# Start-up and tail rework of the raw two-layer fp32r kernel: small loads on the GpSimd queue, per-chunk x semaphores, rescheduled splits, reordered last steps and a split final output chunk

A Trainium2 kernel in raw Bass, reviewed for correctness before it was run.

## The reference

~~~python
import numpy as np
import jax
import jax.numpy as jnp
def _softmax(x, axis=-1):
    return jax.nn.softmax(x, axis=axis)
def _gelu(x):
    return jax.nn.gelu(x, approximate=True)
def _silu(x):
    return jax.nn.silu(x)
def _sigmoid(x):
    return jax.nn.sigmoid(x)
def _layernorm(x, axis=-1, eps=1e-05):
    m = jnp.mean(x, axis=axis, keepdims=True)
    v = jnp.var(x, axis=axis, keepdims=True)
    return (x - m) / jnp.sqrt(v + eps)
def _scatter_add(tgt, idx, src, axis=0):
    return tgt.at[idx].add(src)
def _segment_sum(src, seg, n):
    return jax.ops.segment_sum(src, seg, n)
kernel_name = 'mk_cond_resid_d2_seqx_r4_8e3c13'
def setup_inputs(seed: int=0):
    np.random.seed(seed)
    _w = jnp.asarray
    def _rec_inputs():
        import jax
        import jax.numpy as jnp
        _rk = jax.random.key(seed)
        x = -0.000125 + 0.9999 * jax.random.normal(jax.random.fold_in(_rk, 1), (2, 1024, 256), jnp.float32)
        _lenS = 1024 - jax.random.randint(jax.random.fold_in(_rk, 7), (2,), 0, max(1, 1024 // 4) + 1, jnp.int32)
        _lenS2 = 1024 - jax.random.randint(jax.random.fold_in(_rk, 8), (2,), 0, max(1, 1024 // 4) + 1, jnp.int32)
        itok_B_0_7 = jax.random.randint(jax.random.fold_in(_rk, 11), (2,), 0, 8, jnp.int32)
        return (x, itok_B_0_7)
    x, itok_B_0_7 = _rec_inputs()
    def _L0_cond_setup():
        import jax, jax.numpy as jnp
        import numpy as np
        IN, HID, OUT, PART, E = (256, 1024, 256, 64, 8)
        B, N = (16, 512)
        key = jax.random.key(seed)
        ks = jax.random.split(key, 8)
        s1 = 1.0 / np.sqrt(IN)
        s2 = 1.0 / np.sqrt(HID)
        return {'x': jax.random.normal(ks[0], (B, N, IN), dtype=jnp.float32), 'indices': jax.random.randint(ks[1], (B,), 0, E, dtype=jnp.int64), 'W1': jax.random.uniform(ks[2], (IN, HID), jnp.float32, -s1, s1), 'b1': jax.random.uniform(ks[3], (HID,), jnp.float32, -s1, s1), 'W2': jax.random.uniform(ks[4], (HID, OUT - PART), jnp.float32, -s2, s2), 'b2': jax.random.uniform(ks[5], (OUT - PART,), jnp.float32, -s2, s2), 'We': jax.random.uniform(ks[6], (E, HID, PART), jnp.float32, -s2, s2), 'be': jax.random.uniform(ks[7], (E, PART), jnp.float32, -s2, s2)}
    _L0_cond_all = _L0_cond_setup()
    _L0_cond_in = {k: v for k, v in _L0_cond_all.items() if k in ('W1', 'b1', 'W2', 'b2', 'We', 'be')}
    del _L0_cond_all
    def _L1_cond_setup():
        import jax, jax.numpy as jnp
        import numpy as np
        S, O, H = (8, 256, 256)
        B, N = (32, 128)
        key = jax.random.key(seed)
        k1, k2, k3, k4 = jax.random.split(key, 4)
        x = jax.random.normal(k1, (B, N, H), dtype=jnp.float32)
        subject_id = jax.random.randint(k2, (B,), 0, S)
        wbound = jnp.sqrt(2.0 / 6.0) * jnp.sqrt(3.0 / H)
        weight = jax.random.uniform(k3, (S, O, H), minval=-wbound, maxval=wbound, dtype=jnp.float32)
        bbound = 1.0 / jnp.sqrt(H)
        bias = jax.random.uniform(k4, (S, O), minval=-bbound, maxval=bbound, dtype=jnp.float32)
        return {'x': x, 'subject_id': subject_id, 'weight': weight, 'bias': bias}
    _L1_cond_all = _L1_cond_setup()
    _L1_cond_in = {k: v for k, v in _L1_cond_all.items() if k in ('weight', 'bias')}
    del _L1_cond_all
    return {'x': x, 'itok_B_0_7': itok_B_0_7, 'L0_cond_W1': _L0_cond_in['W1'], 'L0_cond_b1': _L0_cond_in['b1'], 'L0_cond_W2': _L0_cond_in['W2'], 'L0_cond_b2': _L0_cond_in['b2'], 'L0_cond_We': _L0_cond_in['We'], 'L0_cond_be': _L0_cond_in['be'], 'L1_cond_weight': _L1_cond_in['weight'], 'L1_cond_bias': _L1_cond_in['bias']}
def reference(x, itok_B_0_7, L0_cond_W1, L0_cond_b1, L0_cond_W2, L0_cond_b2, L0_cond_We, L0_cond_be, L1_cond_weight, L1_cond_bias):
    import jax
    import jax.numpy as jnp
    def _L0_cond_ref(x, indices, W1, b1, W2, b2, We, be):
        import jax, jax.numpy as jnp
        import numpy as np
        IN, HID, OUT, PART, E = (256, 1024, 256, 64, 8)
        B, N = (16, 512)
        h = jax.nn.gelu(jnp.einsum('bni,ih->bnh', x, W1) + b1, approximate=False)
        shared_x = jnp.einsum('bnh,ho->bno', h, W2) + b2
        We_sel = We[indices]
        be_sel = be[indices]
        expert_x = jnp.einsum('bnh,bhp->bnp', h, We_sel) + be_sel[:, None, :]
        return jnp.concatenate([shared_x, expert_x], axis=-1)
    def _L1_cond_ref(x, subject_id, weight, bias):
        import jax, jax.numpy as jnp
        import numpy as np
        S, O, H = (8, 256, 256)
        B, N = (32, 128)
        W = weight[subject_id]
        b = bias[subject_id]
        y = jnp.einsum('bnh,boh->bno', x, W) + b[:, None, :]
        return y
    x = x + _L0_cond_ref(x, itok_B_0_7, L0_cond_W1, L0_cond_b1, L0_cond_W2, L0_cond_b2, L0_cond_We, L0_cond_be)
    x = x + _L1_cond_ref(x, itok_B_0_7, L1_cond_weight, L1_cond_bias)
    return x
_drawn_inputs = setup_inputs
def setup_inputs(seed=0):
    import zlib
    import numpy as np
    out = dict(_drawn_inputs(seed))
    spreads = {}
    factors = {'L0_cond_b1': 4.805, 'L0_cond_b2': 3.632, 'L0_cond_be': 6.346}
    for name, (base, spread) in spreads.items():
        noise = np.random.default_rng([zlib.crc32(name.encode()), seed]).standard_normal(out[name].shape)
        drawn = base * np.exp(spread * noise) if base else spread * noise
        out[name] = jnp.asarray(drawn.astype(out[name].dtype))
    for name, factor in factors.items():
        out[name] = (out[name] * factor).astype(out[name].dtype)
    return out
~~~

## The kernel before

This version passed the check below.

~~~python
from contextlib import ExitStack
import concourse.bass as bass
from concourse import mybir
F32 = mybir.dt.float32
F32R = mybir.dt.float32r
I32 = mybir.dt.int32
ACT = mybir.ActivationFunctionType
ALU = mybir.AluOpType
P = 128
TOK = 512
A_BANKS = 4
H_SLOTS = 5
LAG = 3
WARM = 7
def two_layer_kernel(nc, xT, idx, w1, b1, w2, expert_w, expert_b, out):
    NT, _, KI, _ = xT.shape
    _, NJ, _, _ = w1.shape
    B = idx.shape[1]
    E = expert_w.shape[0]
    SH = w2.shape[2]
    D = KI * P
    PART = D - SH
    OC = D // P
    TPB = NT // B
    STEPS = NT * NJ
    W1_PIECES = [(0, 1), (1, 2), (2, 4), (4, 6), (6, 8)]
    V_PIECES = [(0, 2), (2, 4), (4, 8)]
    def piece_of(pieces, j):
        return next(n for n, (lo, hi) in enumerate(pieces) if lo <= j < hi)
    with ExitStack() as ctx:
        def sb(name, shape, dt=F32):
            return ctx.enter_context(nc.sbuf_tensor(name, shape, dt))
        def sem(name):
            return ctx.enter_context(nc.semaphore(name))
        x_raw = sb("x_raw", [P, NT, KI, TOK])
        x_hi = sb("x_hi", [P, NT, KI, TOK], F32R)
        x_lo = sb("x_lo", [P, NT, KI, TOK], F32R)
        w1_raw = sb("w1_raw", [P, NJ, KI, P])
        w1_hi = sb("w1_hi", [P, NJ, KI, P], F32R)
        w1_lo = sb("w1_lo", [P, NJ, KI, P], F32R)
        w2_raw = sb("w2_raw", [P, NJ, SH])
        ex_raw = sb("ex_raw", [P, B, NJ * PART + KI * D])
        v_hi = sb("v_hi", [P, B, NJ, D], F32R)
        v_lo = sb("v_lo", [P, B, NJ, D], F32R)
        l1_hi = sb("l1_hi", [P, B, KI, D], F32R)
        l1_lo = sb("l1_lo", [P, B, KI, D], F32R)
        b1_col = sb("b1_col", [P, NJ])
        eb_col = sb("eb_col", [P, B, 2 * KI])
        idx_sb = sb("idx_sb", [1, B], I32)
        h_full = sb("h_full", [P, H_SLOTS, TOK])
        h_hi = sb("h_hi", [P, H_SLOTS, TOK], F32R)
        h_lo = sb("h_lo", [P, H_SLOTS, TOK], F32R)
        x1_full = sb("x1_full", [P, 2, OC, TOK])
        x1_hi = sb("x1_hi", [P, 2, OC, TOK], F32R)
        x1_lo = sb("x1_lo", [P, 2, OC, TOK], F32R)
        o_sb = sb("o_sb", [P, 2, OC, TOK])
        warm = sb("warm", [P, TOK], mybir.dt.bfloat16)
        warm_act = sb("warm_act", [P, 1])
        a_ps = [ctx.enter_context(nc.psum_tensor(f"a_ps{n}", [P, TOK], F32)) for n in range(A_BANKS)]
        y_ps = [ctx.enter_context(nc.psum_tensor(f"y_ps{n}", [P, TOK], F32)) for n in range(OC)]
        z_ps = [ctx.enter_context(nc.psum_tensor(f"z_ps{n}", [P, TOK], F32)) for n in range(OC)]
        idx_in = sem("idx_in")
        b1_in = sem("b1_in")
        w1_in = [sem(f"w1_in{n}") for n in range(len(W1_PIECES))]
        x_in = [[sem(f"x_in{t}_{k}") for k in range(KI)] for t in range(NT)]
        w2_in = [sem(f"w2_in{n}") for n in range(len(V_PIECES))]
        ex_in = [sem(f"ex_in{b}") for b in range(B)]
        eb_in = [sem(f"eb_in{b}") for b in range(B)]
        warm_set = sem("warm_set")
        x_hi_ready = sem("x_hi_ready")
        x_lo_ready = sem("x_lo_ready")
        w1_hi_ready = sem("w1_hi_ready")
        w1_lo_ready = sem("w1_lo_ready")
        v_hi_ready = sem("v_hi_ready")
        v_lo_ready = sem("v_lo_ready")
        l1_hi_ready = sem("l1_hi_ready")
        l1_lo_ready = sem("l1_lo_ready")
        a_done = sem("a_done")
        gelu_done = sem("gelu_done")
        h_ready = sem("h_ready")
        b_done = sem("b_done")
        y_done = sem("y_done")
        x1_ready = sem("x1_ready")
        x1_hi_ready = sem("x1_hi_ready")
        x1_lo_ready = sem("x1_lo_ready")
        z_done = sem("z_done")
        o_ready = sem("o_ready")
        stored = [sem(f"stored{n}") for n in range(2)]
        block = ctx.enter_context(nc.Block())
        @block.sync
        def _(sp):
            def load_w1(n):
                lo, hi = W1_PIECES[n]
                sp.dma_start(w1_raw[:, lo:hi], w1[:, lo:hi]).then_inc(w1_in[n], 16)
            def load_w2(n):
                lo, hi = V_PIECES[n]
                sp.dma_start(w2_raw[:, lo:hi], w2[:, lo:hi]).then_inc(w2_in[n], 16)
            def load_x(t, k):
                sp.dma_start(x_raw[:, t, k], xT[t, :, k]).then_inc(x_in[t][k], 16)
            load_x(0, 0)
            load_w1(0)
            load_x(0, 1)
            load_w1(1)
            sp.dma_start(idx_sb[:], idx).then_inc(idx_in, 16)
            sp.dma_start(b1_col[:], b1).then_inc(b1_in, 16)
            load_w1(2)
            load_w2(0)
            sp.wait_ge(idx_in, 16)
            expert = [sp.value_load(idx_sb[0:1, b:b + 1], min_val=0, max_val=E - 1) for b in range(B)]
            def load_expert(b):
                sp.dma_start(ex_raw[:, b], expert_w[bass.ds(expert[b], 1)].rearrange("e p n -> p (e n)"))\
                    .then_inc(ex_in[b], 16)
                sp.dma_start(eb_col[:, b], expert_b[bass.ds(expert[b], 1)].rearrange("e p n -> p (e n)"))\
                    .then_inc(eb_in[b], 16)
            load_expert(0)
            load_w1(3)
            load_w2(1)
            load_w1(4)
            load_w2(2)
            for t in range(1, NT):
                for k in range(KI):
                    load_x(t, k)
                if t < B:
                    load_expert(t)
            for t in range(NT):
                for c in range(OC):
                    sp.wait_ge(o_ready, OC * t + c + 1)
                    sp.dma_start(out[t, :, c], o_sb[:, t % 2, c]).then_inc(stored[t % 2], 16)
            for n in range(2):
                sp.wait_ge(stored[n], 16 * OC * (NT // 2))
        def w2_of(n):
            lo, hi = V_PIECES[n]
            return w2_raw[:, lo:hi]
        def we_of(b, n):
            lo, hi = V_PIECES[n]
            return ex_raw[:, b, 0:NJ * PART].rearrange("p (j c) -> p j c", j=NJ)[:, lo:hi]
        def l1_of(b):
            return ex_raw[:, b, NJ * PART:].rearrange("p (k c) -> p k c", k=KI)
        @block.scalar
        def _(act):
            def split_x_hi(t):
                for k in range(KI):
                    act.wait_ge(x_in[t][k], 16)
                    nc.scalar.activation(x_hi[:, t, k], x_raw[:, t, k], ACT.Copy).then_inc(x_hi_ready, 1)
            def split_w1_hi(n):
                lo, hi = W1_PIECES[n]
                act.wait_ge(w1_in[n], 16)
                nc.scalar.activation(w1_hi[:, lo:hi], w1_raw[:, lo:hi], ACT.Copy).then_inc(w1_hi_ready, 1)
            def split_v_hi(b, n):
                lo, hi = V_PIECES[n]
                act.wait_ge(w2_in[n], 16)
                nc.scalar.activation(v_hi[:, b, lo:hi, 0:SH], w2_of(n), ACT.Copy).then_inc(v_hi_ready, 1)
                act.wait_ge(ex_in[b], 16)
                nc.scalar.activation(v_hi[:, b, lo:hi, SH:D], we_of(b, n), ACT.Copy).then_inc(v_hi_ready, 1)
            def split_l1_hi(b):
                act.wait_ge(ex_in[b], 16)
                nc.scalar.activation(l1_hi[:, b], l1_of(b), ACT.Copy).then_inc(l1_hi_ready, 1)
            def gelu(s):
                act.wait_ge(a_done, s + 1)
                if s >= H_SLOTS:
                    act.wait_ge(b_done, s - H_SLOTS + 1)
                j = s % NJ
                nc.scalar.activation(h_hi[:, s % H_SLOTS], a_ps[s % A_BANKS][:], ACT.Gelu, bias=b1_col[:, j:j + 1])
                nc.scalar.activation(h_full[:, s % H_SLOTS], a_ps[s % A_BANKS][:], ACT.Gelu,
                                     bias=b1_col[:, j:j + 1]).then_inc(gelu_done, 1)
            def split_x1_hi(t):
                for c in range(OC):
                    act.wait_ge(x1_ready, OC * t + c + 1)
                    if t >= 2:
                        act.wait_ge(z_done, OC * (t - 1))
                    nc.scalar.activation(x1_hi[:, t % 2, c], x1_full[:, t % 2, c], ACT.Copy).then_inc(x1_hi_ready, 1)
            act.wait_ge(warm_set, 2)
            nc.scalar.activation(warm_act[:], warm_act[:], ACT.Gelu)
            split_w1_hi(0)
            split_x_hi(0)
            for n in range(1, 3):
                split_w1_hi(n)
            act.wait_ge(b1_in, 16)
            split_v_hi(0, 0)
            gelu(0)
            split_w1_hi(3)
            split_v_hi(0, 1)
            gelu(1)
            split_w1_hi(4)
            gelu(2)
            split_v_hi(0, 2)
            extra = {4: lambda: split_l1_hi(0), 5: lambda: split_x_hi(1)}
            for n in range(len(V_PIECES)):
                extra[NJ * TPB - 5 + n] = lambda n=n: split_v_hi(1, n)
            extra[NJ * TPB - 2] = lambda: split_l1_hi(1)
            for t in range(2, NT):
                extra[NJ * (t - 1) + 2] = lambda t=t: split_x_hi(t)
            for s in range(3, STEPS):
                if s % NJ == LAG and s > NJ:
                    split_x1_hi(s // NJ - 1)
                gelu(s)
                if s in extra:
                    extra[s]()
            split_x1_hi(NT - 1)
        @block.vector
        def _(dve):
            def split_x_lo(t):
                for k in range(KI):
                    dve.wait_ge(x_hi_ready, KI * t + k + 1)
                    nc.vector.tensor_tensor(x_lo[:, t, k], x_raw[:, t, k], x_hi[:, t, k].bitcast(F32),
                                            ALU.subtract).then_inc(x_lo_ready, 1)
            def split_w1_lo(n):
                lo, hi = W1_PIECES[n]
                dve.wait_ge(w1_hi_ready, n + 1)
                nc.vector.tensor_tensor(w1_lo[:, lo:hi], w1_raw[:, lo:hi], w1_hi[:, lo:hi].bitcast(F32),
                                        ALU.subtract).then_inc(w1_lo_ready, 1)
            def split_v_lo(b, n):
                lo, hi = V_PIECES[n]
                dve.wait_ge(v_hi_ready, 2 * (b * len(V_PIECES) + n) + 1)
                nc.vector.tensor_tensor(v_lo[:, b, lo:hi, 0:SH], w2_of(n),
                                        v_hi[:, b, lo:hi, 0:SH].bitcast(F32), ALU.subtract).then_inc(v_lo_ready, 1)
                dve.wait_ge(v_hi_ready, 2 * (b * len(V_PIECES) + n) + 2)
                nc.vector.tensor_tensor(v_lo[:, b, lo:hi, SH:D], we_of(b, n),
                                        v_hi[:, b, lo:hi, SH:D].bitcast(F32), ALU.subtract).then_inc(v_lo_ready, 1)
            def split_l1_lo(b):
                dve.wait_ge(l1_hi_ready, b + 1)
                nc.vector.tensor_tensor(l1_lo[:, b], l1_of(b), l1_hi[:, b].bitcast(F32),
                                        ALU.subtract).then_inc(l1_lo_ready, 1)
            def split_h(s):
                dve.wait_ge(gelu_done, s + 1)
                n = s % H_SLOTS
                nc.vector.tensor_tensor(h_lo[:, n], h_full[:, n], h_hi[:, n].bitcast(F32),
                                        ALU.subtract).then_inc(h_ready, 1)
            def residual_x1(t):
                b = t // TPB
                for c in range(OC):
                    dve.wait_ge(y_done, OC * t + c + 1)
                    if c == 0 and t % TPB == 0:
                        dve.wait_ge(eb_in[b], 16)
                    nc.vector.scalar_tensor_tensor(x1_full[:, t % 2, c], y_ps[c][:], eb_col[:, b, c:c + 1],
                                                   x_raw[:, t, c], ALU.add, ALU.add).then_inc(x1_ready, 1)
            def split_x1_lo(t):
                for c in range(OC):
                    dve.wait_ge(x1_hi_ready, OC * t + c + 1)
                    nc.vector.tensor_tensor(x1_lo[:, t % 2, c], x1_full[:, t % 2, c],
                                            x1_hi[:, t % 2, c].bitcast(F32), ALU.subtract).then_inc(x1_lo_ready, 1)
            def residual_out(t):
                b = t // TPB
                for c in range(OC):
                    dve.wait_ge(z_done, OC * t + c + 1)
                    if t >= 2:
                        dve.wait_ge(stored[t % 2], 16 * OC * (t // 2))
                    nc.vector.scalar_tensor_tensor(o_sb[:, t % 2, c], z_ps[c][:], eb_col[:, b, OC + c:OC + c + 1],
                                                   x1_full[:, t % 2, c], ALU.add, ALU.add).then_inc(o_ready, 1)
            nc.vector.memset(warm[:], 0.0).then_inc(warm_set, 1)
            nc.vector.memset(warm_act[:], 0.0).then_inc(warm_set, 1)
            split_w1_lo(0)
            split_x_lo(0)
            split_w1_lo(1)
            split_w1_lo(2)
            split_v_lo(0, 0)
            split_h(0)
            split_w1_lo(3)
            split_v_lo(0, 1)
            split_h(1)
            split_w1_lo(4)
            split_h(2)
            split_v_lo(0, 2)
            extra = {4: lambda: split_l1_lo(0), 5: lambda: split_x_lo(1)}
            for n in range(len(V_PIECES)):
                extra[NJ * TPB - 5 + n] = lambda n=n: split_v_lo(1, n)
            extra[NJ * TPB - 2] = lambda: split_l1_lo(1)
            for t in range(2, NT):
                extra[NJ * (t - 1) + 2] = lambda t=t: split_x_lo(t)
            for s in range(3, STEPS):
                if s % NJ == LAG - 1 and s > NJ:
                    residual_x1(s // NJ - 1)
                split_h(s)
                if s % NJ == LAG - 1 and s > NJ:
                    split_x1_lo(s // NJ - 1)
                if s in extra:
                    extra[s]()
                if s % NJ == LAG + 3 and s > NJ:
                    residual_out(s // NJ - 1)
            residual_x1(NT - 1)
            split_x1_lo(NT - 1)
            residual_out(NT - 1)
        @block.tensor
        def _(pe):
            def product_a(s):
                t, j = divmod(s, NJ)
                if s >= A_BANKS:
                    pe.wait_ge(gelu_done, s - A_BANKS + 1)
                n = piece_of(W1_PIECES, j)
                for k in range(KI):
                    if t == 0:
                        pe.wait_ge(w1_hi_ready, n + 1)
                    if j == 0:
                        pe.wait_ge(x_hi_ready, KI * t + k + 1)
                    nc.tensor.matmul(a_ps[s % A_BANKS][:], w1_hi[:, j, k], x_hi[:, t, k], start=(k == 0), stop=False)
                    if t == 0:
                        pe.wait_ge(w1_lo_ready, n + 1)
                    nc.tensor.matmul(a_ps[s % A_BANKS][:], w1_lo[:, j, k], x_hi[:, t, k], start=False, stop=False)
                    if j == 0:
                        pe.wait_ge(x_lo_ready, KI * t + k + 1)
                    last = nc.tensor.matmul(a_ps[s % A_BANKS][:], w1_hi[:, j, k], x_lo[:, t, k],
                                            start=False, stop=(k == KI - 1))
                last.then_inc(a_done, 1)
            def product_b(s):
                t, j = divmod(s, NJ)
                b = t // TPB
                pe.wait_ge(h_ready, s + 1)
                if t % TPB == 0:
                    pe.wait_ge(v_lo_ready, 2 * (b * len(V_PIECES) + piece_of(V_PIECES, j)) + 2)
                n = s % H_SLOTS
                for c in range(OC):
                    if j == 0 and t >= 1:
                        pe.wait_ge(x1_ready, OC * (t - 1) + c + 1)
                    cols = slice(c * P, (c + 1) * P)
                    nc.tensor.matmul(y_ps[c][:], v_lo[:, b, j, cols], h_hi[:, n], start=(j == 0), stop=False)
                    nc.tensor.matmul(y_ps[c][:], v_hi[:, b, j, cols], h_hi[:, n], start=False, stop=False)
                    last = nc.tensor.matmul(y_ps[c][:], v_hi[:, b, j, cols], h_lo[:, n], start=False, stop=(j == NJ - 1))
                    if j == NJ - 1:
                        last.then_inc(y_done, 1)
                    elif c == OC - 1:
                        last.then_inc(b_done, 1)
                if j == NJ - 1:
                    nc.tensor.nop().then_inc(b_done, 1)
            def product_c(t):
                b = t // TPB
                if t % TPB == 0:
                    pe.wait_ge(l1_lo_ready, b + 1)
                for k in range(KI):
                    pe.wait_ge(x1_lo_ready, OC * t + k + 1)
                    for c in range(OC):
                        if k == 0 and t >= 1:
                            pe.wait_ge(o_ready, OC * (t - 1) + c + 1)
                        cols = slice(c * P, (c + 1) * P)
                        nc.tensor.matmul(z_ps[c][:], l1_lo[:, b, k, cols], x1_hi[:, t % 2, k], start=(k == 0), stop=False)
                        nc.tensor.matmul(z_ps[c][:], l1_hi[:, b, k, cols], x1_hi[:, t % 2, k], start=False, stop=False)
                        last = nc.tensor.matmul(z_ps[c][:], l1_hi[:, b, k, cols], x1_lo[:, t % 2, k],
                                                start=False, stop=(k == KI - 1))
                        if k == KI - 1:
                            last.then_inc(z_done, 1)
            pe.wait_ge(warm_set, 1)
            for _ in range(WARM):
                nc.tensor.matmul(z_ps[0][:], warm[:, 0:P], warm[:], start=True, stop=True)
            for s in range(STEPS + LAG):
                if s < STEPS:
                    product_a(s)
                if s % NJ == LAG + 1 and s > NJ and s < STEPS:
                    product_c(s // NJ - 1)
                if s >= LAG:
                    product_b(s - LAG)
            product_c(NT - 1)
def kernel(x, itok_B_0_7, L0_cond_W1, L0_cond_b1, L0_cond_W2, L0_cond_b2, L0_cond_We, L0_cond_be,
           L1_cond_weight, L1_cond_bias):
    import numpy as np
    import concourse.bacc as bacc
    from concourse.bass_utils import run_bass_kernel_spmd
    x, idx, W1, b1, W2, b2, We, be, L1, l1b = (np.asarray(a) for a in (
        x, itok_B_0_7, L0_cond_W1, L0_cond_b1, L0_cond_W2, L0_cond_b2, L0_cond_We, L0_cond_be,
        L1_cond_weight, L1_cond_bias))
    B, N, D = x.shape
    HID = W1.shape[1]
    E, _, PART = We.shape
    KI, NJ, NT = D // P, HID // P, B * N // TOK
    xT = x.reshape(NT, TOK, KI, P).transpose(0, 3, 2, 1)
    w1 = W1.reshape(KI, P, NJ, P).transpose(1, 2, 0, 3)
    b1c = b1.reshape(NJ, P).T
    w2 = W2.reshape(NJ, P, D - PART).transpose(1, 0, 2)
    we = We.reshape(E, NJ, P, PART).transpose(0, 2, 1, 3).reshape(E, P, NJ * PART)
    l1 = L1.transpose(0, 2, 1).reshape(E, KI, P, D).transpose(0, 2, 1, 3).reshape(E, P, KI * D)
    expert_w = np.concatenate([we, l1], axis=2)
    yb = np.concatenate([np.broadcast_to(b2, (E, D - PART)), be], axis=1).reshape(E, KI, P).transpose(0, 2, 1)
    zb = l1b.reshape(E, KI, P).transpose(0, 2, 1)
    expert_b = np.concatenate([yb, zb], axis=2)
    nc = bacc.Bacc("TRN2", target_bir_lowering=False, num_devices=1)
    arrays, aps = {}, []
    for name, a in [("xT", xT), ("idx", idx.reshape(1, B)), ("w1", w1), ("b1", b1c), ("w2", w2),
                    ("expert_w", expert_w), ("expert_b", expert_b)]:
        a = np.ascontiguousarray(a)
        arrays[name] = a
        aps.append(nc.dram_tensor(name, a.shape, mybir.dt.from_np(a.dtype), kind="ExternalInput").ap())
    out = nc.dram_tensor("out", (NT, P, KI, TOK), F32, kind="ExternalOutput").ap()
    two_layer_kernel(nc, *aps, out)
    r = run_bass_kernel_spmd(nc, [arrays], core_ids=[0])
    got = np.asarray(r.results[0]["out"])
    return np.ascontiguousarray(got.transpose(0, 3, 2, 1)).reshape(B, N, D)
~~~

## The change

The change shortens the two ends of the pipeline. At the start, the index and bias loads move to the GpSimd queue, VectorE rounds the first x chunk itself, and the splits are reordered around the gelus. At the end, the last three product_b steps run one output chunk at a time so that the first residual can start early. The last token tile's second output chunk is also cut into two halves, so that residual, store and matmul can overlap.

~~~diff
--- before.py
+++ after.py
@@ -26,8 +26,13 @@
     W1_PIECES = [(0, 1), (1, 2), (2, 4), (4, 6), (6, 8)]
     V_PIECES = [(0, 2), (2, 4), (4, 8)]
     def piece_of(pieces, j):
         return next(n for n, (lo, hi) in enumerate(pieces) if lo <= j < hi)
+    def out_parts(t):
+        parts = [(c, slice(0, TOK)) for c in range(OC)]
+        if t == NT - 1:
+            parts[-1:] = [(OC - 1, slice(0, TOK // 2)), (OC - 1, slice(TOK // 2, TOK))]
+        return parts
     with ExitStack() as ctx:
         def sb(name, shape, dt=F32):
             return ctx.enter_context(nc.sbuf_tensor(name, shape, dt))
         def sem(name):
@@ -66,9 +71,9 @@
         w2_in = [sem(f"w2_in{n}") for n in range(len(V_PIECES))]
         ex_in = [sem(f"ex_in{b}") for b in range(B)]
         eb_in = [sem(f"eb_in{b}") for b in range(B)]
         warm_set = sem("warm_set")
-        x_hi_ready = sem("x_hi_ready")
+        x_hi_ready = [[sem(f"x_hi_ready{t}_{k}") for k in range(KI)] for t in range(NT)]
         x_lo_ready = sem("x_lo_ready")
         w1_hi_ready = sem("w1_hi_ready")
         w1_lo_ready = sem("w1_lo_ready")
         v_hi_ready = sem("v_hi_ready")
@@ -100,10 +105,8 @@
             load_x(0, 0)
             load_w1(0)
             load_x(0, 1)
             load_w1(1)
-            sp.dma_start(idx_sb[:], idx).then_inc(idx_in, 16)
-            sp.dma_start(b1_col[:], b1).then_inc(b1_in, 16)
             load_w1(2)
             load_w2(0)
             sp.wait_ge(idx_in, 16)
             expert = [sp.value_load(idx_sb[0:1, b:b + 1], min_val=0, max_val=E - 1) for b in range(B)]
@@ -122,27 +125,30 @@
                     load_x(t, k)
                 if t < B:
                     load_expert(t)
             for t in range(NT):
-                for c in range(OC):
-                    sp.wait_ge(o_ready, OC * t + c + 1)
-                    sp.dma_start(out[t, :, c], o_sb[:, t % 2, c]).then_inc(stored[t % 2], 16)
+                for n, (c, cols) in enumerate(out_parts(t)):
+                    sp.wait_ge(o_ready, OC * t + n + 1)
+                    sp.dma_start(out[t, :, c, cols], o_sb[:, t % 2, c, cols]).then_inc(stored[t % 2], 16)
             for n in range(2):
-                sp.wait_ge(stored[n], 16 * OC * (NT // 2))
+                sp.wait_ge(stored[n], 16 * sum(len(out_parts(t)) for t in range(n, NT, 2)))
         def w2_of(n):
             lo, hi = V_PIECES[n]
             return w2_raw[:, lo:hi]
         def we_of(b, n):
             lo, hi = V_PIECES[n]
             return ex_raw[:, b, 0:NJ * PART].rearrange("p (j c) -> p j c", j=NJ)[:, lo:hi]
         def l1_of(b):
             return ex_raw[:, b, NJ * PART:].rearrange("p (k c) -> p k c", k=KI)
+        @block.gpsimd
+        def _(pool):
+            pool.dma_start(idx_sb[:], idx).then_inc(idx_in, 16)
+            pool.dma_start(b1_col[:], b1).then_inc(b1_in, 16)
         @block.scalar
         def _(act):
-            def split_x_hi(t):
-                for k in range(KI):
-                    act.wait_ge(x_in[t][k], 16)
-                    nc.scalar.activation(x_hi[:, t, k], x_raw[:, t, k], ACT.Copy).then_inc(x_hi_ready, 1)
+            def split_x_hi(t, k):
+                act.wait_ge(x_in[t][k], 16)
+                nc.scalar.activation(x_hi[:, t, k], x_raw[:, t, k], ACT.Copy).then_inc(x_hi_ready[t][k], 1)
             def split_w1_hi(n):
                 lo, hi = W1_PIECES[n]
                 act.wait_ge(w1_in[n], 16)
                 nc.scalar.activation(w1_hi[:, lo:hi], w1_raw[:, lo:hi], ACT.Copy).then_inc(w1_hi_ready, 1)
@@ -171,40 +177,33 @@
                     nc.scalar.activation(x1_hi[:, t % 2, c], x1_full[:, t % 2, c], ACT.Copy).then_inc(x1_hi_ready, 1)
             act.wait_ge(warm_set, 2)
             nc.scalar.activation(warm_act[:], warm_act[:], ACT.Gelu)
             split_w1_hi(0)
-            split_x_hi(0)
-            for n in range(1, 3):
-                split_w1_hi(n)
+            split_x_hi(0, 1)
+            split_w1_hi(1)
+            split_w1_hi(2)
+            split_v_hi(0, 0)
             act.wait_ge(b1_in, 16)
-            split_v_hi(0, 0)
-            gelu(0)
-            split_w1_hi(3)
-            split_v_hi(0, 1)
-            gelu(1)
-            split_w1_hi(4)
-            gelu(2)
-            split_v_hi(0, 2)
-            extra = {4: lambda: split_l1_hi(0), 5: lambda: split_x_hi(1)}
+            extra = {0: [(split_w1_hi, 3)], 1: [(split_w1_hi, 4), (split_v_hi, 0, 1)], 2: [(split_v_hi, 0, 2)],
+                     4: [(split_l1_hi, 0)]}
+            for t in range(1, NT):
+                extra[NJ * (t - 1) + 5] = [(split_x_hi, t, k) for k in range(KI)]
             for n in range(len(V_PIECES)):
-                extra[NJ * TPB - 5 + n] = lambda n=n: split_v_hi(1, n)
-            extra[NJ * TPB - 2] = lambda: split_l1_hi(1)
-            for t in range(2, NT):
-                extra[NJ * (t - 1) + 2] = lambda t=t: split_x_hi(t)
-            for s in range(3, STEPS):
+                extra[NJ * (TPB - 1) + n] = [(split_v_hi, 1, n)]
+            extra[NJ * (TPB - 1) + 4] = [(split_l1_hi, 1)]
+            for s in range(STEPS):
                 if s % NJ == LAG and s > NJ:
                     split_x1_hi(s // NJ - 1)
                 gelu(s)
-                if s in extra:
-                    extra[s]()
+                for split, *args in extra.get(s, ()):
+                    split(*args)
             split_x1_hi(NT - 1)
         @block.vector
         def _(dve):
-            def split_x_lo(t):
-                for k in range(KI):
-                    dve.wait_ge(x_hi_ready, KI * t + k + 1)
-                    nc.vector.tensor_tensor(x_lo[:, t, k], x_raw[:, t, k], x_hi[:, t, k].bitcast(F32),
-                                            ALU.subtract).then_inc(x_lo_ready, 1)
+            def split_x_lo(t, k):
+                dve.wait_ge(x_hi_ready[t][k], 1)
+                nc.vector.tensor_tensor(x_lo[:, t, k], x_raw[:, t, k], x_hi[:, t, k].bitcast(F32),
+                                        ALU.subtract).then_inc(x_lo_ready, 1)
             def split_w1_lo(n):
                 lo, hi = W1_PIECES[n]
                 dve.wait_ge(w1_hi_ready, n + 1)
                 nc.vector.tensor_tensor(w1_lo[:, lo:hi], w1_raw[:, lo:hi], w1_hi[:, lo:hi].bitcast(F32),
@@ -228,9 +227,12 @@
                                         ALU.subtract).then_inc(h_ready, 1)
             def residual_x1(t):
                 b = t // TPB
                 for c in range(OC):
-                    dve.wait_ge(y_done, OC * t + c + 1)
+                    if c < OC - 1:
+                        dve.wait_ge(y_done, (OC - 1) * t + c + 1)
+                    else:
+                        dve.wait_ge(b_done, NJ * (t + 1))
                     if c == 0 and t % TPB == 0:
                         dve.wait_ge(eb_in[b], 16)
                     nc.vector.scalar_tensor_tensor(x1_full[:, t % 2, c], y_ps[c][:], eb_col[:, b, c:c + 1],
                                                    x_raw[:, t, c], ALU.add, ALU.add).then_inc(x1_ready, 1)
@@ -240,42 +242,40 @@
                     nc.vector.tensor_tensor(x1_lo[:, t % 2, c], x1_full[:, t % 2, c],
                                             x1_hi[:, t % 2, c].bitcast(F32), ALU.subtract).then_inc(x1_lo_ready, 1)
             def residual_out(t):
                 b = t // TPB
-                for c in range(OC):
-                    dve.wait_ge(z_done, OC * t + c + 1)
+                for n, (c, cols) in enumerate(out_parts(t)):
+                    dve.wait_ge(z_done, OC * t + n + 1)
                     if t >= 2:
                         dve.wait_ge(stored[t % 2], 16 * OC * (t // 2))
-                    nc.vector.scalar_tensor_tensor(o_sb[:, t % 2, c], z_ps[c][:], eb_col[:, b, OC + c:OC + c + 1],
-                                                   x1_full[:, t % 2, c], ALU.add, ALU.add).then_inc(o_ready, 1)
+                    nc.vector.scalar_tensor_tensor(o_sb[:, t % 2, c, cols], z_ps[c][:, cols],
+                                                   eb_col[:, b, OC + c:OC + c + 1], x1_full[:, t % 2, c, cols],
+                                                   ALU.add, ALU.add).then_inc(o_ready, 1)
             nc.vector.memset(warm[:], 0.0).then_inc(warm_set, 1)
             nc.vector.memset(warm_act[:], 0.0).then_inc(warm_set, 1)
+            dve.wait_ge(x_in[0][0], 16)
+            nc.vector.tensor_copy(x_hi[:, 0, 0], x_raw[:, 0, 0]).then_inc(x_hi_ready[0][0], 1)
+            split_x_lo(0, 0)
             split_w1_lo(0)
-            split_x_lo(0)
+            split_x_lo(0, 1)
             split_w1_lo(1)
             split_w1_lo(2)
             split_v_lo(0, 0)
-            split_h(0)
-            split_w1_lo(3)
-            split_v_lo(0, 1)
-            split_h(1)
-            split_w1_lo(4)
-            split_h(2)
-            split_v_lo(0, 2)
-            extra = {4: lambda: split_l1_lo(0), 5: lambda: split_x_lo(1)}
+            extra = {0: [(split_w1_lo, 3)], 1: [(split_w1_lo, 4), (split_v_lo, 0, 1)], 2: [(split_v_lo, 0, 2)],
+                     4: [(split_l1_lo, 0)]}
+            for t in range(1, NT):
+                extra[NJ * (t - 1) + 5] = [(split_x_lo, t, k) for k in range(KI)]
             for n in range(len(V_PIECES)):
-                extra[NJ * TPB - 5 + n] = lambda n=n: split_v_lo(1, n)
-            extra[NJ * TPB - 2] = lambda: split_l1_lo(1)
-            for t in range(2, NT):
-                extra[NJ * (t - 1) + 2] = lambda t=t: split_x_lo(t)
-            for s in range(3, STEPS):
+                extra[NJ * (TPB - 1) + n] = [(split_v_lo, 1, n)]
+            extra[NJ * (TPB - 1) + 4] = [(split_l1_lo, 1)]
+            for s in range(STEPS):
                 if s % NJ == LAG - 1 and s > NJ:
                     residual_x1(s // NJ - 1)
                 split_h(s)
                 if s % NJ == LAG - 1 and s > NJ:
                     split_x1_lo(s // NJ - 1)
-                if s in extra:
-                    extra[s]()
+                for split, *args in extra.get(s, ()):
+                    split(*args)
                 if s % NJ == LAG + 3 and s > NJ:
                     residual_out(s // NJ - 1)
             residual_x1(NT - 1)
             split_x1_lo(NT - 1)
@@ -286,68 +286,71 @@
                 t, j = divmod(s, NJ)
                 if s >= A_BANKS:
                     pe.wait_ge(gelu_done, s - A_BANKS + 1)
                 n = piece_of(W1_PIECES, j)
+                bank = a_ps[s % A_BANKS]
                 for k in range(KI):
+                    if j == 0:
+                        pe.wait_ge(x_hi_ready[t][k], 1)
                     if t == 0:
                         pe.wait_ge(w1_hi_ready, n + 1)
+                    nc.tensor.matmul(bank[:], w1_hi[:, j, k], x_hi[:, t, k], start=(k == 0), stop=False)
                     if j == 0:
-                        pe.wait_ge(x_hi_ready, KI * t + k + 1)
-                    nc.tensor.matmul(a_ps[s % A_BANKS][:], w1_hi[:, j, k], x_hi[:, t, k], start=(k == 0), stop=False)
+                        pe.wait_ge(x_lo_ready, KI * t + k + 1)
+                    nc.tensor.matmul(bank[:], w1_hi[:, j, k], x_lo[:, t, k], start=False, stop=False)
                     if t == 0:
                         pe.wait_ge(w1_lo_ready, n + 1)
-                    nc.tensor.matmul(a_ps[s % A_BANKS][:], w1_lo[:, j, k], x_hi[:, t, k], start=False, stop=False)
-                    if j == 0:
-                        pe.wait_ge(x_lo_ready, KI * t + k + 1)
-                    last = nc.tensor.matmul(a_ps[s % A_BANKS][:], w1_hi[:, j, k], x_lo[:, t, k],
-                                            start=False, stop=(k == KI - 1))
+                    last = nc.tensor.matmul(bank[:], w1_lo[:, j, k], x_hi[:, t, k], start=False, stop=(k == KI - 1))
                 last.then_inc(a_done, 1)
-            def product_b(s):
+            def product_b(s, chunks):
                 t, j = divmod(s, NJ)
                 b = t // TPB
                 pe.wait_ge(h_ready, s + 1)
                 if t % TPB == 0:
                     pe.wait_ge(v_lo_ready, 2 * (b * len(V_PIECES) + piece_of(V_PIECES, j)) + 2)
                 n = s % H_SLOTS
-                for c in range(OC):
+                for c in chunks:
                     if j == 0 and t >= 1:
                         pe.wait_ge(x1_ready, OC * (t - 1) + c + 1)
-                    cols = slice(c * P, (c + 1) * P)
-                    nc.tensor.matmul(y_ps[c][:], v_lo[:, b, j, cols], h_hi[:, n], start=(j == 0), stop=False)
-                    nc.tensor.matmul(y_ps[c][:], v_hi[:, b, j, cols], h_hi[:, n], start=False, stop=False)
-                    last = nc.tensor.matmul(y_ps[c][:], v_hi[:, b, j, cols], h_lo[:, n], start=False, stop=(j == NJ - 1))
-                    if j == NJ - 1:
+                    out_cols = slice(c * P, (c + 1) * P)
+                    nc.tensor.matmul(y_ps[c][:], v_lo[:, b, j, out_cols], h_hi[:, n], start=(j == 0), stop=False)
+                    nc.tensor.matmul(y_ps[c][:], v_hi[:, b, j, out_cols], h_hi[:, n], start=False, stop=False)
+                    last = nc.tensor.matmul(y_ps[c][:], v_hi[:, b, j, out_cols], h_lo[:, n],
+                                            start=False, stop=(j == NJ - 1))
+                    if c == OC - 1:
+                        last.then_inc(b_done, 1)
+                    elif j == NJ - 1:
                         last.then_inc(y_done, 1)
-                    elif c == OC - 1:
-                        last.then_inc(b_done, 1)
-                if j == NJ - 1:
-                    nc.tensor.nop().then_inc(b_done, 1)
             def product_c(t):
                 b = t // TPB
                 if t % TPB == 0:
                     pe.wait_ge(l1_lo_ready, b + 1)
                 for k in range(KI):
-                    pe.wait_ge(x1_lo_ready, OC * t + k + 1)
-                    for c in range(OC):
+                    final = k == KI - 1
+                    pe.wait_ge(x1_hi_ready, OC * t + k + 1)
+                    for c, cols in out_parts(t) if final else [(c, slice(0, TOK)) for c in range(OC)]:
                         if k == 0 and t >= 1:
                             pe.wait_ge(o_ready, OC * (t - 1) + c + 1)
-                        cols = slice(c * P, (c + 1) * P)
-                        nc.tensor.matmul(z_ps[c][:], l1_lo[:, b, k, cols], x1_hi[:, t % 2, k], start=(k == 0), stop=False)
-                        nc.tensor.matmul(z_ps[c][:], l1_hi[:, b, k, cols], x1_hi[:, t % 2, k], start=False, stop=False)
-                        last = nc.tensor.matmul(z_ps[c][:], l1_hi[:, b, k, cols], x1_lo[:, t % 2, k],
-                                                start=False, stop=(k == KI - 1))
-                        if k == KI - 1:
+                        out_cols = slice(c * P, (c + 1) * P)
+                        z, hi, lo = z_ps[c][:, cols], x1_hi[:, t % 2, k, cols], x1_lo[:, t % 2, k, cols]
+                        nc.tensor.matmul(z, l1_lo[:, b, k, out_cols], hi, start=(k == 0), stop=False)
+                        nc.tensor.matmul(z, l1_hi[:, b, k, out_cols], hi, start=False, stop=False)
+                        pe.wait_ge(x1_lo_ready, OC * t + k + 1)
+                        last = nc.tensor.matmul(z, l1_hi[:, b, k, out_cols], lo, start=False, stop=final and cols.stop == TOK)
+                        if final:
                             last.then_inc(z_done, 1)
             pe.wait_ge(warm_set, 1)
             for _ in range(WARM):
                 nc.tensor.matmul(z_ps[0][:], warm[:, 0:P], warm[:], start=True, stop=True)
-            for s in range(STEPS + LAG):
-                if s < STEPS:
-                    product_a(s)
-                if s % NJ == LAG + 1 and s > NJ and s < STEPS:
+            for s in range(STEPS):
+                product_a(s)
+                if s % NJ == LAG + 1 and s > NJ:
                     product_c(s // NJ - 1)
                 if s >= LAG:
-                    product_b(s - LAG)
+                    product_b(s - LAG, range(OC))
+            for c in range(OC):
+                for s in range(STEPS - LAG, STEPS):
+                    product_b(s, [c])
             product_c(NT - 1)
 def kernel(x, itok_B_0_7, L0_cond_W1, L0_cond_b1, L0_cond_W2, L0_cond_b2, L0_cond_We, L0_cond_be,
            L1_cond_weight, L1_cond_bias):
     import numpy as np
~~~

## The check

The check is the build for the chip, then a run in the instruction-level simulator with its race detector on. The run must end, and the outputs must be finite and agree with the reference within bounds. The ways it can end:

A. it passes
B. a data race: two accesses to the same memory (SBUF, PSUM or DRAM) that nothing orders, a PSUM bank conflict among them
C. a semaphore race: a wait that different increments can meet, or an increment or clear that is not ordered with a wait and can change what the wait sees
D. deadlock or hang: instructions wait on each other for ever, whether the build finds the cycle, the simulator stops, or the run times out
E. NaN or inf turns up in an output or on the way
F. wrong values: finite, but they differ from the reference by more than the check allows
G. a read of memory that was never written or still holds another tile's data, or an access out of bounds
H. the build refuses the kernel: no space, an operand or instruction that the hardware rules do not allow, or a check of the builder such as low-precision accumulation
I. the chip stops the program with an error

## The review, before the run

Sizes: NT=4, NJ=8, KI=OC=2, TPB=2, STEPS=32. `out_parts(3)` is chunk 0 whole, then chunk 1 as columns 0:256 and 256:512. Every other t has two whole parts.

**Final output chunk, PSUM (least trusted).** `z_ps[1]` is [128, 512] fp32, which is exactly one 2 KiB bank.
- In `product_c(3)` with k=1, the third matmul on columns 0:256 raises `z_done` to 8. PE then goes straight on to three matmuls on columns 256:512 of the same tensor.
- VectorE's `residual_out(3)` at n=1 waits `z_done >= 2*3+1+1 = 8`, then reads `z_ps[c][:, cols]` for columns 0:256.
- Nothing makes that read wait for `z_done` 9, and nothing makes PE's second-half matmuls wait for `o_ready` 8. A PE write and a VectorE read of one bank, on all four quadrants, are therefore unordered.
- The bytes are disjoint, but the Trainium skill's PSUM page makes bank × quadrant the unit of collision and says disjoint columns still collide.
- In time it may be close. VectorE first reads all 512 columns of `z_ps[0]` after `z_done` 7, and PE may nearly finish meanwhile. That is timing, not an ordering edge.
- Earlier code kept every concurrent pair in different banks: `y_ps[0]`/`y_ps[1]`, `z_ps[0]`/`z_ps[1]` and the four `a_ps`.

**The same place, accumulation flags.** k=0 starts the whole bank once. Both halves at k=1 use `start=False`, and only the last has `stop=True`. The sums are right, though the first half is read while the bank's group is formally open. That is a smaller risk.

**b_done / y_done.** `b_done` now rises on the c=1 last matmul of every step, 32 in all. `y_done` rises once per t, on c=0, 4 in all. `residual_x1(t)` waits `y_done >= t+1`, then `b_done >= 8(t+1)`, so at t=3 it waits 4 and 32. The tail gives `b_done` 30, 31 and 32 in the second chunk pass. Safe. The h slots for steps 29–31 are 4, 0 and 1, and no later gelu overwrites them.

**z_done / o_ready / stored.** `z_done` and `o_ready` both reach 2+2+2+3 = 9, and the t=3 waits are 7, 8 and 9. `stored[0]` ends at 64 and `stored[1]` at 80, matching the new sum. The reuse wait is `stored >= 32` at t=2 and t=3. It is met before that tile's first store is issued, as before.

**x_hi_ready.** There is one semaphore per (t, k), each with one increment. VectorE sets [0][0] and ScalarE sets the rest, so increments from two engines never mix. `split_x_lo(0, 0)` waits on the semaphore of the `tensor_copy` before it, closing the same-engine dependency. `x_lo_ready` keeps t, k order.

**Schedules.** The `extra` keys are 0, 1, 2, 4, 5, 8, 9, 10, 12, 13 and 21, with no overwrites, and the order is the same on ScalarE and VectorE. W1 piece 3 follows gelu(0) and is needed by product_a(4); piece 4 follows gelu(1) and is needed by product_a(6). V pieces for b=1 come at steps 8–10 and are first needed by product_b(16). The layer-1 split for b=1 comes at step 12, before product_c(2). No wait cycle found.

**product_c operands.** The `x1_hi_ready` wait precedes the hi matmuls and the `x1_lo_ready` wait precedes the lo one. x1 slot reuse is still guarded by `z_done >= OC*(t-1)`.

**GpSimd loads.** `idx_in` gates `value_load` and `b1_in` gates the first biased gelu. Safe.

**Build and numerics.** The slices are legal, about 50 semaphores are used, and the copy's output is declared fp32r like the other rounded operands. The order of the three products changes only rounding.

Every byte-level dependency and count closes. The open suspicion is the shared bank `z_ps[1]`. A detector that follows PSUM by bank must object; one that follows bytes only would let it pass.

Chances: A 0.24, B 0.64, C 0.02, D 0.02, E 0.01, F 0.02, G 0.02, H 0.02, I 0.01.

Forecast: B.

## The result

The version failed with a data race.

~~~text
PsumBankConflict: PSUM bank conflict (core 0): DVE READ(z_ps1) and the earlier PE WRITE(z_ps1) both use PSUM bank 7, partitions 0-31, and nothing orders them: the earlier instruction is PE instruction #442 and engine DVE is only synchronized with PE instructions through #439. Two engines may not access one 2048-byte PSUM bank within the same 32-partition quadrant at the same time, reads included and whether or not their bytes overlap (here partitions 0-127 on PE and 0-127 on DVE): the bank is one single-ported RAM per partition and the hardware does not arbitrate. On trn2 the NEFF runs to completion and NRT reports TRAINIUM_NC_ERROR_TYPE_PSUM_COLLISION (NRT_EXEC_COMPLETED_WITH_ERR, code 1004), a colliding read can return corrupted data and a colliding Activation or DVE write is mostly dropped; measured for every pairing of a PE write, an Activation read or write and a DVE read or write in one block, clean across quadrants and across banks. Order the two with a semaphore wait, or put them on different banks. (neuron-cc's scheduler fences such pairs, in a pass concourse does not run; Tile serializes the accesses to each PSUM bank.)
Prior Instruction I-1122 :  PE Matmult wait:S[x1_lo_ready]>=8 out=[dt.float32@z_ps1_set+256:[[512, 128], [1, 256]]] in=[dt.float32r@x1_lo_set+1792:[[2048, 128], [1, 256]], dt.float32r@l1_hi_set+896:[[1024, 128], [1, 128]]] start_tensor_calc=False stop_tensor_calc=True tile_size=(128, 128) tile_position=(0, 0)  update:S[z_done]++1
Current Instruction I-508 : DVE TensorScalarPtr wait:S[stored1]>=32 out=[dt.float32@o_sb_set+1536:[[2048, 128], [1, 256]]] in=[dt.float32@z_ps1_set:[[512, 128], [1, 256]], dt.float32@eb_col_set+7:[[8, 128], [1, 1]], dt.float32@x1_full_set+1536:[[2048, 128], [1, 256]]] op0=AluOpType.add reverse0=False op1=AluOpType.add reverse1=False apply_transpose=False is_tensor_scalar_addr=False is_scalar_tensor_tensor=True is_tensor_tensor_scan=False negate_second_output=False  update:S[o_ready]++1
~~~

## The repair

A later version passed the same check. Against the failing version:

~~~diff
--- before.py
+++ after.py
@@ -27,11 +27,6 @@
     V_PIECES = [(0, 2), (2, 4), (4, 8)]
     def piece_of(pieces, j):
         return next(n for n, (lo, hi) in enumerate(pieces) if lo <= j < hi)
-    def out_parts(t):
-        parts = [(c, slice(0, TOK)) for c in range(OC)]
-        if t == NT - 1:
-            parts[-1:] = [(OC - 1, slice(0, TOK // 2)), (OC - 1, slice(TOK // 2, TOK))]
-        return parts
     with ExitStack() as ctx:
         def sb(name, shape, dt=F32):
             return ctx.enter_context(nc.sbuf_tensor(name, shape, dt))
@@ -64,6 +59,11 @@
         a_ps = [ctx.enter_context(nc.psum_tensor(f"a_ps{n}", [P, TOK], F32)) for n in range(A_BANKS)]
         y_ps = [ctx.enter_context(nc.psum_tensor(f"y_ps{n}", [P, TOK], F32)) for n in range(OC)]
         z_ps = [ctx.enter_context(nc.psum_tensor(f"z_ps{n}", [P, TOK], F32)) for n in range(OC)]
+        def out_parts(t):
+            if t < NT - 1:
+                return [(c, slice(0, TOK), z_ps[c]) for c in range(OC)]
+            whole = [(c, slice(0, TOK), z_ps[c]) for c in range(OC - 1)]
+            return whole + [(OC - 1, slice(0, TOK // 2), z_ps[OC - 1]), (OC - 1, slice(TOK // 2, TOK), a_ps[0])]
         idx_in = sem("idx_in")
         b1_in = sem("b1_in")
         w1_in = [sem(f"w1_in{n}") for n in range(len(W1_PIECES))]
@@ -126,7 +126,7 @@
                 if t < B:
                     load_expert(t)
             for t in range(NT):
-                for n, (c, cols) in enumerate(out_parts(t)):
+                for n, (c, cols, _) in enumerate(out_parts(t)):
                     sp.wait_ge(o_ready, OC * t + n + 1)
                     sp.dma_start(out[t, :, c, cols], o_sb[:, t % 2, c, cols]).then_inc(stored[t % 2], 16)
             for n in range(2):
@@ -243,11 +243,11 @@
                                             x1_hi[:, t % 2, c].bitcast(F32), ALU.subtract).then_inc(x1_lo_ready, 1)
             def residual_out(t):
                 b = t // TPB
-                for n, (c, cols) in enumerate(out_parts(t)):
+                for n, (c, cols, z) in enumerate(out_parts(t)):
                     dve.wait_ge(z_done, OC * t + n + 1)
                     if t >= 2:
                         dve.wait_ge(stored[t % 2], 16 * OC * (t // 2))
-                    nc.vector.scalar_tensor_tensor(o_sb[:, t % 2, c, cols], z_ps[c][:, cols],
+                    nc.vector.scalar_tensor_tensor(o_sb[:, t % 2, c, cols], z[:, cols],
                                                    eb_col[:, b, OC + c:OC + c + 1], x1_full[:, t % 2, c, cols],
                                                    ALU.add, ALU.add).then_inc(o_ready, 1)
             nc.vector.memset(warm[:], 0.0).then_inc(warm_set, 1)
@@ -327,15 +327,15 @@
                 for k in range(KI):
                     final = k == KI - 1
                     pe.wait_ge(x1_hi_ready, OC * t + k + 1)
-                    for c, cols in out_parts(t) if final else [(c, slice(0, TOK)) for c in range(OC)]:
+                    for c, cols, bank in out_parts(t):
                         if k == 0 and t >= 1:
                             pe.wait_ge(o_ready, OC * (t - 1) + c + 1)
                         out_cols = slice(c * P, (c + 1) * P)
-                        z, hi, lo = z_ps[c][:, cols], x1_hi[:, t % 2, k, cols], x1_lo[:, t % 2, k, cols]
+                        z, hi, lo = bank[:, cols], x1_hi[:, t % 2, k, cols], x1_lo[:, t % 2, k, cols]
                         nc.tensor.matmul(z, l1_lo[:, b, k, out_cols], hi, start=(k == 0), stop=False)
                         nc.tensor.matmul(z, l1_hi[:, b, k, out_cols], hi, start=False, stop=False)
                         pe.wait_ge(x1_lo_ready, OC * t + k + 1)
-                        last = nc.tensor.matmul(z, l1_hi[:, b, k, out_cols], lo, start=False, stop=final and cols.stop == TOK)
+                        last = nc.tensor.matmul(z, l1_hi[:, b, k, out_cols], lo, start=False, stop=final)
                         if final:
                             last.then_inc(z_done, 1)
             pe.wait_ge(warm_set, 1)
~~~

## Which parts matter

Each of these was run through the same check:

- only the part of the repair at lines 67 to 67 (from `idx_in = sem("idx_in")`) of the failing version: was refused by the build ("ValueError: too many values to unpack (expected 2) /   line 389, in kernel: two_layer_kernel(nc, *aps, out) /   line 100, in two_layer_kernel: @block.sync")
- only the part of the repair at lines 129 to 246 (from `for n, (c, cols) in enumerate(out_parts(t)):`) of the failing version: was refused by the build ("ValueError: not enough values to unpack (expected 3, got 2) /   line 384, in kernel: two_layer_kernel(nc, *aps, out) /   line 95, in two_layer_kernel: @block.sync")
- only the part of the repair at lines 330 to 330 (from `for c, cols in out_parts(t) if final else [(c, slice(0, TOK)) for c in`) of the failing version: was refused by the build ("ValueError: not enough values to unpack (expected 3, got 2) /   line 384, in kernel: two_layer_kernel(nc, *aps, out) /   line 283, in two_layer_kernel: @block.tensor")
- the repair without its part at lines 30 to 34 (from `def out_parts(t):`) of the failing version: passed the check
- the repair without its part at lines 129 to 246 (from `for n, (c, cols) in enumerate(out_parts(t)):`) of the failing version: was refused by the build ("ValueError: too many values to unpack (expected 2) /   line 384, in kernel: two_layer_kernel(nc, *aps, out) /   line 95, in two_layer_kernel: @block.sync")
- the repair without its part at lines 250 to 250 (from `nc.vector.scalar_tensor_tensor(o_sb[:, t % 2, c, cols], z_ps[c][:, col`) of the failing version: gave wrong values ("output 0 (2, 1024, 256): relative error 1.758e-01 (under 2e-2 is asked for); farthest at (1, 902, 180): -2.5480518341064453 for 1.2751734256744385")

## Why

The fault is the halving of the last chunk of the last token tile, in `out_parts` and in `product_c`. With NT=4 and OC=2, `out_parts(3)` is chunk 0 whole, then chunk 1 as columns 0:256 and 256:512. Both halves go through `z, hi, lo = z_ps[c][:, cols], ...`. `z_ps[1]` is 512 fp32 per partition, one whole 2048-byte bank, so both halves lie in one bank.

In the last pass (t=3, k=1), PE issues three matmuls per part, and the third raises `z_done`. Counting OC*3 = 6 from the earlier tiles, chunk 0 brings `z_done` to 7, the first half to 8 and the second half to 9. After 8, PE goes straight on to the second half. Its only `o_ready` wait sits under `if k == 0 and t >= 1`, so it does not apply here.

On VectorE, `residual_out(3)` at n=1 waits `z_done >= 8` and then reads columns 0:256. That orders the read after the first half but not after the second.

The message shows exactly this pair.
- PE #442 writes `z_ps1_set+256`, has `stop_tensor_calc=True` and updates `z_done`. It is the last matmul of the second half.
- The DVE instruction reads `z_ps1_set` at offset 0. It writes `o_sb` at 1536 = 1024 + 512, which is t % 2 = 1 and c = 1, and it waits `stored1 >= 32`.
- DVE is synchronized through #439. With three matmuls per part, #439 is the first half's last matmul and #440 to #442 are the second half.

The message calls the PE write the earlier one. The detector therefore objects to the missing ordering, not to a bad value seen in that run.

The repair gives the second half a bank of its own: `(OC - 1, slice(TOK // 2, TOK), a_ps[0])`. PE writes it with `bank[:, cols]`, and VectorE reads it with `z[:, cols]`. After `z_done` 8, PE writes only `a_ps[0]` while VectorE reads `z_ps[1]`.

`a_ps[0]` is free by then. Its last user is step 28, and `product_b(28)` waits `h_ready >= 29`, which follows that step's gelus. The conflict is removed, not hidden, and the overlap of the two halves is kept.

`product_c` must now use `out_parts(t)` at k=0 as well, so that the k=0 product of columns 256:512 also lands in `a_ps[0]`. Each half is then its own group in its own bank, which is why `stop=final` fits. The `stop=final` line was not run alone.

The runs of parts sort out the rest.
- Keeping the old `out_parts` passes, because the later definition replaces the name. Its deletion is tidying.
- The new definition and its unpacking sites belong together; each listed piece alone, or the repair without the store and residual unpacking, is refused by the build.
- Leaving out only the read through `z` gives wrong values. The farthest point, (1, 902, 180), is flat token 1926, column 390 of tile 3, channel chunk 1. VectorE reads `z_ps[1]` columns 256:512 there, which tile 3 no longer writes, so tile 2's product remains.

The start-up work, the per-chunk `x_hi_ready` semaphores, the schedules and the `b_done` change stay in the passing version, so they are not the cause.

Ordering instead of moving should also work: VectorE waiting `z_done >= 9` before reading the first half. It would cost overlap, and it is not run. What the collision would do to this output on silicon is not shown.

## On a chip

Yes, if the two accesses overlap in time: the Trainium skill's PSUM page reports that a TensorE write and a VectorE read of one bank and quadrant, even at disjoint columns, end the run with status 1004 and can give the reader wrong data. Nothing in the code rules the overlap out, but no chip run of this kernel is shown, so how often it would strike is open.

## The review in hindsight

The review was right in letter and place. The deciding step was to treat the two halves of `z_ps[1]` as one bank and not as two column ranges, and then look for an edge in both directions: "Nothing makes that read wait for `z_done` 9, and nothing makes PE's second-half matmuls wait for `o_ready` 8."

It checked this with the real values 7, 8 and 9. It also set aside the likely timing with "That is timing, not an ordering edge." The message bears that out: the PE write came earlier in the run and was still reported.

The counts it closed elsewhere (`b_done` 32, `stored` 64 and 80, the `extra` keys) agree with the repair, which leaves those counts as they were and passes. The chance left on A rested on a detector that follows bytes only; the tool states that it goes by bank and quadrant "whether or not their bytes overlap".

## What to carry to other kernels

When a PSUM result is split so that one engine drains a part while PE fills the next, compare banks and 32-partition quadrants, not columns. A part being drained and a part being filled need different banks or different quadrants, or a semaphore wait that keeps the drain and the later matmuls apart. When a part moves to another bank, move every matmul of its accumulation group and the reader too; a reader left on the old bank got stale finite values here. Check also that the borrowed bank's last reader is ordered before the first new write.
